# Four graph layers: diffusion, perceptron, masked attention and additive attention

A Trainium2 kernel in raw Bass, and a series of changes to it. Each change is traced through the code, then its result is given.

The kernel keeps the node features of all 16 batches in `m.X` and passes them through four layers, each of which rewrites `m.X`. Every layer gives each engine its own queue in a block, and loops over batches or groups, often through `pairs`, which overlaps the stages of neighbouring batches on two buffers chosen by parity. Order between engines, and between dependent instructions of one engine, comes from counting semaphores. Most of the counts used in the loops start with a credit of two batches, and `after(b, per, k)` computes the count to wait for. Matmuls that need more precision use a high and a low part in `three_pass`, and `Norm` splits normalisation between the Vector engine and the Pool.

## The kernel

This version passes the check below. Parts that the changes do not touch are left out, as marked.

~~~python
from contextlib import ExitStack
from math import comb
import concourse.bass as bass
from concourse import mybir
F32 = mybir.dt.float32
F32R = mybir.dt.float32r
BF16 = mybir.dt.bfloat16
ALU = mybir.AluOpType
ACT = mybir.ActivationFunctionType
AX = mybir.AxisListType
P = 128
B, N, D = 16, 512, 128
NT = N // P
STEPS = 8
DT = 1.0 / STEPS
BABY = 3
H, HD = 4, D // 4
CH = 256 // P
EPS = 1e-5
MASKED = -1.0e30
CREDIT = 2
def after(b, per, k=None):
    return (b + CREDIT) * per + (per if k is None else k)
def hold(eng, gate):
    eng.sem_inc(gate, 1)
def flat(ap):
    return ap.rearrange("p a b -> p (a b)")
def three_pass(pe, out, stat, mov, start=True, stop=True):
    pe.matmul(out, stat[0], mov[0], start=start, stop=False)
    pe.matmul(out, stat[0], mov[1], start=False, stop=False)
    return pe.matmul(out, stat[1], mov[0], start=False, stop=stop)
class Memory:
    pass
def setup_constants(nc, ctx, m, ins, bank):
    def sb(name, shape, dt=F32):
        return ctx.enter_context(nc.sbuf_tensor(name, shape, dt))
# ... lines 37 to 43 left out
def layer0_setup(nc, ctx, m, ins, bank):
    def keep(name, shape, dt=F32):
        return ctx.enter_context(nc.sbuf_tensor(name, shape, dt))
# ... lines 47 to 51 left out
    with ExitStack() as own:
        def sb(name, shape, dt=F32):
            return own.enter_context(nc.sbuf_tensor(name, shape, dt))
        sems = []
        def sem(name):
            sems.append(nc.alloc_semaphore(name))
            return sems[-1]
        A = sb("A", [P, NT, N])
        A1 = sb("A1", [P, NT, N])
        L = sb("L", [P, NT, N])
# ... lines 62 to 73 left out
        RP = sb("RP", [P, 9, D])
# ... lines 75 to 77 left out
        Y = sb("Y", [P, 2, NT])
# ... lines 79 to 97 left out
        def _(sp):
            sp.dma_start(A[:], ins["adj"].rearrange("(t p) m -> p t m", p=P)).then_inc(a_in, 16)
            sp.dma_start(w_sb[:], ins["L0_gnn_w"]).then_inc(small_in, 16)
            sp.dma_start(fc[:], ins["L0_gnn_fc_in_w"]).then_inc(small_in, 16)
            sp.dma_start(d_col[:], ins["L0_gnn_d"].rearrange("(p a) -> p a", a=1)).then_inc(small_in, 16)
            sp.dma_start(b_col[:], ins["L0_gnn_fc_in_b"].rearrange("(p a) -> p a", a=1)).then_inc(small_in, 16)
            with nc.allow_non_contiguous_dma(reason="512 words once"):
                sp.dma_start(al[:], ins["L0_gnn_alpha_train"].rearrange("(t p) -> p t", p=P)).then_inc(small_in, 16)
            for b in range(0, B, 4):
                sp.dma_start(m.X[:, b:b + 4].rearrange("p b t d -> p (b t) d"),
                             ins["x"][b:b + 4].rearrange("b (t p) d -> p (b t) d", p=P)).then_inc(x_in, 16)
            sp.wait_ge(x_in, 16 * (B // 4))
        @block.gpsimd
        def _(pool):
            pool.memset(m.ident[:], 0.0).then_inc(pool_c, 1)
            pool.memset(ones[:], 1.0).then_inc(pool_c, 1)
            pool.memset(m.neg_half[:], -0.5).then_inc(pool_c, 1)
            pool.wait_ge(pool_c, 3)
            pool.affine_select(out=m.ident[:], in_=m.ident[:], compare_op=ALU.not_equal, fill=1.0, base=0,
                               pattern=[[-1, P]], channel_multiplier=1).then_inc(pool_c, 1)
            pool.wait_ge(v_deg, 4)
            pool.tensor_tensor(dinv[:], deg[:, 2], m.neg_half[:, 0:NT], ALU.pow).then_inc(p_dinv, 1)
# ... lines 120 to 140 left out
        def _(dve):
# ... lines 142 to 144 left out
            dve.tensor_scalar(d_col[:], d_col[:], 0.0, 1.0, ALU.max, ALU.min).then_inc(v_dc, 1)
            dve.tensor_scalar(bB[:], ones[:], b_col[:], None, ALU.mult).then_inc(v_bB, 1)
            dve.wait_ge(exp_a, 1)
            dve.tensor_scalar(col[:, 3, :], ea[:], 1.0, None, ALU.add).then_inc(v_col, 1)
            dve.wait_ge(v_col, 1)
            dve.reciprocal(col[:, 4, :], col[:, 3, :]).then_inc(v_col, 1)
            dve.wait_ge(v_col, 2)
            dve.tensor_scalar(c_c, col[:, 4, :], DT / 2, None, ALU.mult).then_inc(v_col, 1)
            dve.wait_ge(v_col, 3)
            dve.tensor_scalar(c_d, c_c, -1.0, 1.0 - DT, ALU.mult, ALU.add).then_inc(v_col, 1)
            dve.wait_ge(v_col, 4)
            dve.wait_ge(a_in, 16)
            for t in range(NT):
                dve.tensor_scalar(L[:, t], A[:, t], c_c[:, t:t + 1], None, ALU.mult).then_inc(v_L, 1)
            dve.wait_ge(v_L, NT)
            for t in range(NT):
                s = slice(t * P, t * P + P)
                dve.scalar_tensor_tensor(out=L[:, t, s], in0=m.ident[:], scalar=c_d[:, t:t + 1], in1=L[:, t, s],
                                         op0=ALU.mult, op1=ALU.add).then_inc(v_L, 1)
            dve.wait_ge(t_wT, 1)
            dve.tensor_copy(wT[:], bank[4][:, 0:D]).then_inc(v_wT, 1)
            dve.wait_ge(v_dc, 1)
            dve.wait_ge(v_wT, 1)
            dve.tensor_scalar(wTs[:], wT[:], d_col[:], DT, ALU.mult, ALU.mult).then_inc(v_wT, 1)
            dve.wait_ge(v_L, 2 * NT)
            dve.tensor_copy(flat(Lr[0][:]), flat(L[:])).then_inc(v_Lhi, 1)
            dve.wait_ge(v_Lhi, 1)
            dve.tensor_tensor(flat(Lr[1][:]), flat(L[:]), flat(Lr[0][:].bitcast(F32)), ALU.subtract).then_inc(v_Llo, 1)
            dve.tensor_scalar(flat(m.mask_ij[:]), flat(A[:]), 0.0, MASKED, ALU.is_equal, ALU.mult).then_inc(v_mij, 1)
            for q in range(NT):
                dve.wait_ge(t_AT, q + 1)
                dve.tensor_scalar(m.mask_ji[:, q], bank[q][:], 0.0, MASKED, ALU.is_equal, ALU.mult).then_inc(v_mji, 1)
            dve.tensor_copy(flat(A1[:]), flat(A[:])).then_inc(v_A1, 1)
            dve.wait_ge(v_A1, 1)
# ... lines 179 to 182 left out
            for t in range(NT):
                s = slice(t * P, t * P + P)
                dve.tensor_tensor_reduce(out=junk[:], in0=A1[:, t, s], in1=m.ident[:], scale=1.0, scalar=0.0,
                                         op0=ALU.mult, op1=ALU.add, accum_out=diag[:, t:t + 1]).then_inc(v_A1, 1)
                dve.wait_ge(v_A1, 2 + NT + t)
            dve.tensor_reduce(deg[:, 0], A1[:], AX.X, ALU.add).then_inc(v_deg, 1)
# ... lines 189 to 202 left out
            for t in range(NT):
                dve.tensor_scalar(A1[:, t], A1[:, t], dinv[:, t:t + 1], None, ALU.mult).then_inc(v_As, 1)
            for q in range(NT):
                dve.wait_ge(c_Ahh, q + 1)
# ... lines 207 to 215 left out
            for j in range(9):
                dve.tensor_scalar(Pf[:, j], in_bank(4, 8 - j), float(comb(8, j)), None, ALU.mult).then_inc(v_P, 1)
            nP = 9
            for k in range(8):
                dve.wait_ge(v_P, nP)
                for j in range(8 - k):
                    dve.scalar_tensor_tensor(out=Pf[:, j], in0=RP[:, k], scalar=DT * comb(j + k, j), in1=Pf[:, j],
                                             op0=ALU.mult, op1=ALU.add).then_inc(v_P, 1)
                    nP += 1
            dve.wait_ge(v_P, nP)
# ... lines 226 to 231 left out
            for j in range(9):
                dve.tensor_scalar(cB[:, j], in_bank(4, 8 - j), float(comb(8, j)), None, ALU.mult).then_inc(v_cB, 1)
            dve.wait_ge(t_Y2, 1)
            dve.tensor_copy(Y[:, 1], bank[7][:, 8:8 + NT]).then_inc(v_Y2, 1)
# ... lines 236 to 238 left out
            for i in (1, 2):
                for t in range(NT):
                    dve.scalar_tensor_tensor(out=m.bias[:, t], in0=c_view[:, :, i], scalar=Y[:, i - 1, t:t + 1],
                                             in1=c_view[:, :, 0] if i == 1 else m.bias[:, t],
                                             op0=ALU.mult, op1=ALU.add).then_inc(v_bias, 1)
                dve.wait_ge(v_bias, NT * i)
            for q in range(NT):
# ... lines 246 to 305 left out
    nc.all_engine_barrier()
def pairs(eng, steps, depth, step):
    def alive(s):
        return [0 <= s - k < steps for k in range(depth)]
    lead = (depth - 1) + (depth - 1) % 2
    for s in range(lead):
        step(s, s % 2, alive(s), s // 2)
    with eng.Fori(lead // 2, steps // 2) as r:
        for parity in range(2):
            step(r * 2 + parity, parity, [True] * depth, r)
    for s in range(steps, steps + depth - 1):
        step(s, s % 2, alive(s), s // 2)
def tile_of(X, b, t):
    return X[:, bass.ds(b, 1), t].rearrange("p a d -> p (a d)")
def batch_of(X, b):
    return X[:, bass.ds(b, 1)].rearrange("p a t d -> p (a t) d")
def batch_flat(X, b):
    return X[:, bass.ds(b, 1)].rearrange("p a t d -> p (a t d)")
class Norm:
    def __init__(self, nc, ctx, m, name):
        self.m = m
        self.stats = [ctx.enter_context(nc.sbuf_tensor(f"{name}_stats{k}", [P, 4, 6], F32)) for k in range(2)]
        self.aggr = [ctx.enter_context(nc.sbuf_tensor(f"{name}_aggr{k}", [P, 4, 2], F32)) for k in range(2)]
        self.rstd = [ctx.enter_context(nc.sbuf_tensor(f"{name}_rstd{k}", [P, 4], F32)) for k in range(2)]
        self.gate = ctx.enter_context(nc.semaphore(f"{name}_gate"))
        self.s_stats, self.s_aggr, self.s_eps, self.s_rstd, self.s_x = (
            ctx.enter_context(nc.semaphore(f"{name}_{x}")) for x in ("stats", "aggr", "eps", "rstd", "x"))
    def credit_dve(self, dve, per=1):
        dve.sem_inc(self.s_stats, 4 * CREDIT * per)
        dve.sem_inc(self.s_aggr, 4 * CREDIT * per)
        dve.sem_inc(self.s_x, 4 * CREDIT * per)
    def credit_pool(self, pool, per=1):
        pool.sem_inc(self.s_eps, CREDIT * per)
        pool.sem_inc(self.s_rstd, CREDIT * per)
    def statistics(self, dve, i, parity, r):
        dve.wait_ge(self.s_eps, i - 1)
        for k in range(4):
            dve.bn_stats(self.stats[parity][:, k], r[:, k]).then_inc(self.s_stats, 1)
        dve.wait_ge(self.s_stats, i * 4 + 4)
        hold(dve, self.gate)
        for k in range(4):
            dve.bn_aggr(self.aggr[parity][:, k], self.stats[parity][:, k]).then_inc(self.s_aggr, 1)
    def root(self, pool, i, parity):
        rstd = self.rstd[parity]
        pool.wait_ge(self.s_aggr, i * 4 + 4)
        pool.wait_ge(self.s_x, (i - 1) * 4)
        hold(pool, self.gate)
        pool.tensor_scalar(rstd[:], self.aggr[parity][:, :, 1], EPS, 1.0, ALU.add, ALU.mult).then_inc(self.s_eps, 1)
        pool.wait_ge(self.s_eps, i + 1)
        pool.tensor_tensor(rstd[:], rstd[:], self.m.neg_half[:, 0:4], ALU.pow).then_inc(self.s_rstd, 1)
    def apply(self, dve, i, parity, r, out):
        dve.wait_ge(self.s_rstd, i + 1)
        for k in range(4):
            dve.tensor_scalar(out(k), r[:, k], self.aggr[parity][:, k, 0:1], self.rstd[parity][:, k:k + 1],
                              ALU.subtract, ALU.mult).then_inc(self.s_x, 1)
def layer0(nc, m, bank):
    GB = 4
    groups = B // GB
    with ExitStack() as own:
        def sb(name, shape, dt=F32):
            return own.enter_context(nc.sbuf_tensor(name, shape, dt))
        def sem(name):
            return own.enter_context(nc.semaphore(name))
        Xf = [sb(f"Xf{k}", [P, NT, D]) for k in range(2)]
        Xr = [[sb(f"Xr{k}{h}", [P, NT, D], F32R) for h in range(2)] for k in range(2)]
        yT = [[[sb(f"yT{k}{i}{h}", [P, N], F32R) for h in range(2)] for i in range(BABY)] for k in range(2)]
        G = sb("G", [P, BABY, NT, GB * D])
        z = [sb(f"z{h}", [P, NT, GB * D], F32R) for h in range(2)]
        zf = [sb(f"zf{k}", [P, GB * D]) for k in range(2)]
        norm = Norm(nc, own, m, "n0")
        gate = sem("gate")
        x_st = [sem(f"x_staged{k}") for k in range(2)]
        x_hi = sem("x_high")
        x_lo = sem("x_low")
        y_ps = sem("y_in_psum")
        y_hi = sem("y_high")
        y_lo = sem("y_low")
# ... lines 383 to 392 left out
        def _(sp):
            with sp.Fori(0, B // 2) as r:
                for par in range(2):
                    b = r * 2 + par
                    sp.wait_ge(x_lo, after(b - 2, 1))
                    sp.wait_ge(y_ps, after(b - 2, BABY, 1))
                    hold(sp, gate)
                    sp.dma_start(Xf[par][:], batch_of(m.X, b)).then_inc(x_st[par], 16)
        @block.scalar
        def _(act):
            act.sem_inc(x_hi, CREDIT)
            act.sem_inc(y_hi, CREDIT * BABY)
            act.sem_inc(z_hi, CREDIT * 2 * NT)
            def x_high(b, par, nth):
                act.wait_ge(x_st[par], 16 * nth + 16)
                act.wait_ge(y_ps, after(b - 2, BABY))
                act.copy(flat(Xr[par][0][:]), flat(Xf[par][:])).then_inc(x_hi, 1)
            with act.Fori(0, groups) as g:
                for bb in range(GB):
# ... lines 412 to 414 left out
                    for i in range(BABY):
                        act.wait_ge(y_ps, after(b, BABY, i + 1))
                        act.wait_ge(g_ps, after(b - 2, NT))
                        act.copy(yT[par][i][0][:], psum_y[i][:]).then_inc(y_hi, 1)
# ... lines 419 to 429 left out
        def _(pool):
            norm.credit_pool(pool, NT)
            with pool.Fori(0, groups) as g:
                for t in range(NT):
                    norm.root(pool, (g + CREDIT) * NT + t, t % 2)
# ... lines 435 to 491 left out
        def _(pe):
# ... lines 493 to 495 left out
            with pe.Fori(0, groups) as g:
                for bb in range(GB):
# ... lines 498 to 500 left out
                    for t in range(NT):
                        last = pe.transpose(psum_y[0][:, t * P:t * P + P], Xf[par][:, t], m.ident[:])
                    last.then_inc(y_ps, 1)
                    pe.wait_ge(x_lo, after(b, 1))
                    for i, mat in ((1, m.LT), (2, m.L2T)):
                        pe.wait_ge(y_lo, after(b - 1, BABY, i + 1))
                        for k in range(NT):
                            last = three_pass(pe, psum_y[i][:], [h[:, k] for h in Xr[par]], [h[:, k] for h in mat],
                                              start=(k == 0), stop=(k == NT - 1))
                        last.then_inc(y_ps, 1)
                    for t in range(NT):
                        pe.wait_ge(y_lo, after(b, BABY))
# ... lines 513 to 518 left out
                for k in range(2 * NT):
                    t = k % NT
                    pe.wait_ge(z_lo, after(g, 2 * NT, NT if k < NT else 2 * NT))
                    pe.wait_ge(h_sb, after(g, 2 * NT, k - 1))
                    for q in range(NT):
# ... lines 524 to 530 left out
def layer1(nc, m, ins, bank):
    with ExitStack() as own:
        def sb(name, shape, dt=F32):
            return own.enter_context(nc.sbuf_tensor(name, shape, dt))
# ... lines 535 to 539 left out
        O = sb("O", [P, B, N])
# ... lines 541 to 549 left out
def layer1_first(nc, m, ins, bank, W1T, W2T, par1, par2, Hb, st1):
    with ExitStack() as own:
        def sb(name, shape, dt=F32):
            return own.enter_context(nc.sbuf_tensor(name, shape, dt))
        def sem(name):
            return own.enter_context(nc.semaphore(name))
# ... lines 556 to 567 left out
        def _(sp):
            sp.dma_start(w1[:], ins["L1_gnn_W1"].rearrange("(c p) d -> p c d", p=P)).then_inc(w_in, 16)
            sp.dma_start(flat(w2[:]), ins["L1_gnn_W2"]).then_inc(w_in, 16)
            with nc.allow_non_contiguous_dma(reason="a few hundred words once"):
                for k, n in enumerate(("b1", "g1", "be1")):
                    sp.dma_start(par1[:, k], ins[f"L1_gnn_{n}"].rearrange("(c p) -> p c", p=P)).then_inc(w_in, 16)
                for k, n in enumerate(("b2", "g2", "be2")):
                    sp.dma_start(par2[:, k], ins[f"L1_gnn_{n}"].rearrange("(p a) -> p a", a=1)).then_inc(w_in, 16)
            sp.wait_ge(w_in, 8 * 16)
        @block.scalar
        def _(act):
            for s in (x_hi, a_hi):
                act.sem_inc(s, CREDIT)
            act.sem_inc(h_sb, CREDIT * CH)
            act.wait_ge(w_in, 8 * 16)
            def step(s, par, alive, nth):
                if alive[0]:
                    act.wait_ge(a_ps, after(s - 2, 1))
                    act.copy(flat(Xr[par][0][:]), batch_flat(m.X, s)).then_inc(x_hi, 1)
                    act.wait_ge(a_ps, after(s, 1))
                    act.wait_ge(h_ps, after(s - 2, CH))
                    act.copy(agT[par][0][:], bank[par][:]).then_inc(a_hi, 1)
                if alive[1]:
                    b = s - 1
                    for c in range(CH):
                        act.wait_ge(h_ps, after(b, CH, c + 1))
                        act.activation(Hb[:, c, bass.ds(b, 1)].rearrange("p a n -> p (a n)"),
                                       bank[2 + 2 * (1 - par) + c][:], ACT.Identity,
                                       bias=par1[:, 0, c:c + 1]).then_inc(h_sb, 1)
            pairs(act, B, 2, step)
# ... lines 598 to 607 left out
            def step(s, par, alive, nth):
                if alive[0]:
                    dve.wait_ge(x_hi, after(s, 1))
                    dve.tensor_tensor(flat(Xr[par][1][:]), batch_flat(m.X, s), flat(Xr[par][0][:].bitcast(F32)),
                                      ALU.subtract).then_inc(x_lo, 1)
                    dve.wait_ge(a_hi, after(s, 1))
                    dve.tensor_tensor(agT[par][1][:], bank[par][:], agT[par][0][:].bitcast(F32),
                                      ALU.subtract).then_inc(a_lo, 1)
                if alive[1]:
                    b = s - 1
                    for c in range(CH):
                        dve.wait_ge(h_sb, after(b, CH, c + 1))
                        dve.bn_stats(st1[:, c, bass.ds(b, 1)].rearrange("p a n -> p (a n)"),
                                     Hb[:, c, bass.ds(b, 1)].rearrange("p a n -> p (a n)")).then_inc(h_st, 1)
# ... lines 622 to 647 left out
def batch_norm_affine(nc, m, name, st, par, aff, channels):
    with ExitStack() as own:
        mv = own.enter_context(nc.sbuf_tensor(f"{name}_mv", [P, channels, 2], F32))
        ve = own.enter_context(nc.sbuf_tensor(f"{name}_ve", [P, channels], F32))
        ms = own.enter_context(nc.sbuf_tensor(f"{name}_ms", [P, channels], F32))
        agg = own.enter_context(nc.semaphore(f"{name}_agg"))
        root = own.enter_context(nc.semaphore(f"{name}_root"))
        out = own.enter_context(nc.semaphore(f"{name}_out"))
        block = own.enter_context(nc.Block())
        @block.vector
        def _(dve):
            for c in range(channels):
                dve.bn_aggr(mv[:, c], st[:, c].rearrange("p b s -> p (b s)")).then_inc(agg, 1)
            dve.wait_ge(root, 2)
            dve.tensor_tensor(aff[:, 0], ve[:], par[:, 1], ALU.mult).then_inc(out, 1)
            dve.wait_ge(out, 1)
            dve.tensor_tensor(ms[:], mv[:, :, 0], aff[:, 0], ALU.mult).then_inc(out, 1)
            dve.wait_ge(out, 2)
            dve.tensor_tensor(aff[:, 1], par[:, 2], ms[:], ALU.subtract).then_inc(out, 1)
        @block.gpsimd
        def _(pool):
            pool.wait_ge(agg, channels)
            pool.tensor_scalar(ve[:], mv[:, :, 1], EPS, 1.0, ALU.add, ALU.mult).then_inc(root, 1)
            pool.wait_ge(root, 1)
            pool.tensor_tensor(ve[:], ve[:], m.neg_half[:, 0:channels], ALU.pow).then_inc(root, 1)
def layer1_second(nc, m, bank, W2T, par2, Hb, aff1, O, st2):
    with ExitStack() as own:
        def sb(name, shape, dt=F32):
            return own.enter_context(nc.sbuf_tensor(name, shape, dt))
        def sem(name):
            return own.enter_context(nc.semaphore(name))
# ... lines 679 to 684 left out
        def _(act):
            act.sem_inc(relu, CREDIT * CH)
            act.sem_inc(o_sb, CREDIT)
            def step(s, par, alive, nth):
                if alive[0]:
                    for c in range(CH):
                        act.wait_ge(h_lo, after(s - 2, CH, c + 1))
                        act.activation(hf[par][:, c], Hb[:, c, bass.ds(s, 1)].rearrange("p a n -> p (a n)"), ACT.Relu,
                                       scale=aff1[:, 0, c:c + 1], bias=aff1[:, 1, c:c + 1]).then_inc(relu, 1)
                if alive[1]:
                    b = s - 1
                    act.wait_ge(o_ps, after(b, 1))
                    act.activation(O[:, bass.ds(b, 1)].rearrange("p a n -> p (a n)"), bank[1 - par][:], ACT.Identity,
                                   bias=par2[:, 0, 0:1]).then_inc(o_sb, 1)
            pairs(act, B, 2, step)
        @block.vector
        def _(dve):
            dve.sem_inc(h_hi, CREDIT * CH)
            dve.sem_inc(h_lo, CREDIT * CH)
            dve.sem_inc(o_st, CREDIT)
            def step(s, par, alive, nth):
                if alive[0]:
                    dve.wait_ge(o_ps, after(s - 2, 1))
                    for c in range(CH):
                        dve.wait_ge(relu, after(s, CH, c + 1))
                        split(dve, hr[par][0][:, c], hr[par][1][:, c], hf[par][:, c], h_hi, after(s, CH, c + 1), h_lo)
                if alive[1]:
                    b = s - 1
                    dve.wait_ge(o_sb, after(b, 1))
                    dve.bn_stats(st2[:, 0, bass.ds(b, 1)].rearrange("p a n -> p (a n)"),
                                 O[:, bass.ds(b, 1)].rearrange("p a n -> p (a n)")).then_inc(o_st, 1)
            pairs(dve, B, 2, step)
        @block.tensor
        def _(pe):
            pe.sem_inc(o_ps, CREDIT)
            def step(s, par, alive, nth):
                pe.wait_ge(o_sb, after(s - 2, 1))
                for c in range(CH):
                    pe.wait_ge(h_lo, after(s, CH, c + 1))
                    last = three_pass(pe, bank[par][:], [h[:, c] for h in W2T], [h[:, c] for h in hr[par]],
                                      start=(c == 0), stop=(c == CH - 1))
                last.then_inc(o_ps, 1)
            pairs(pe, B, 1, step)
def layer1_last(nc, m, bank, O, aff2):
    with ExitStack() as own:
        def sb(name, shape, dt=F32):
            return own.enter_context(nc.sbuf_tensor(name, shape, dt))
        def sem(name):
            return own.enter_context(nc.semaphore(name))
# ... lines 734 to 739 left out
        def _(act):
            act.sem_inc(bn, CREDIT)
            def step(s, par, alive, nth):
                act.wait_ge(t_ps, after(s - 2, 1))
                act.activation(on[par][:], O[:, bass.ds(s, 1)].rearrange("p a n -> p (a n)"), ACT.Identity,
                               scale=aff2[:, 0, 0:1], bias=aff2[:, 1, 0:1]).then_inc(bn, 1)
            pairs(act, B, 1, step)
        @block.tensor
        def _(pe):
            pe.sem_inc(t_ps, CREDIT)
            def step(s, par, alive, nth):
                pe.wait_ge(bn, after(s, 1))
                pe.wait_ge(res, after(s - 2, 1))
                for t in range(NT):
                    last = pe.transpose(bank[par][:, t * P:t * P + P], on[par][:, t * P:t * P + P], m.ident[:])
                last.then_inc(t_ps, 1)
            pairs(pe, B, 1, step)
        @block.gpsimd
        def _(pool):
            norm.credit_pool(pool)
            pairs(pool, B, 1, lambda s, par, alive, nth: norm.root(pool, s + CREDIT, par))
        @block.vector
        def _(dve):
            dve.sem_inc(res, CREDIT)
            norm.credit_dve(dve)
            def step(s, par, alive, nth):
                if alive[0]:
                    dve.wait_ge(t_ps, after(s, 1))
                    dve.wait_ge(norm.s_x, after(s - 2, 4))
                    dve.tensor_tensor(flat(r[par][:]), bank[par][:], batch_flat(m.X, s), ALU.add).then_inc(res, 1)
                    dve.wait_ge(res, after(s, 1))
                    norm.statistics(dve, s + CREDIT, par, r[par])
                if alive[1]:
                    norm.apply(dve, s - 1 + CREDIT, 1 - par, r[1 - par], lambda k: tile_of(m.X, s - 1, k))
            pairs(dve, B, 2, step)
def layer2(nc, m, ins, bank, wide):
    SCALE = float(HD) ** -0.5
    JP = NT // 2
    TILES = H * NT
    with ExitStack() as own:
        def sb(name, shape, dt=F32):
            return own.enter_context(nc.sbuf_tensor(name, shape, dt))
        def sem(name):
            return own.enter_context(nc.semaphore(name))
        W = sb("W", [P, 3 * D])
# ... lines 785 to 809 left out
        stacked = [sem(f"stacked{k}") for k in range(2)]
        s_ps = sem("scores"); s_mx = sem("row_max")
        n_sb = sem("negated"); n_ps = sem("neg_turned"); n_row = sem("neg_row_out")
        row_in = [sem(f"row_in{k}") for k in range(2)]
        t_ps = sem("scores_t"); t_exp = sem("exp_done")
        av = sem("values")
        rcp = sem("reciprocal"); o_n = sem("out_normed"); o_ps = sem("out_turned"); o_r = sem("residual")
        gate = sem("gate")
        psO, psD = bank[4], bank[5]
        even, odd = bank[6], bank[7]
        score_bank = [odd, even]
        block = own.enter_context(nc.Block())
        def before(par, nth):
            return nth if par else nth - 1
        @block.sync
        def _(sp):
            sp.dma_start(W[:], ins["L2_gnn_W"]).then_inc(w_in, 16)
            def step(s, par, alive, nth):
                sp.wait_ge(t_ps, after(s - 2, JP * H))
                hold(sp, gate)
                sp.wait_ge(q_lo, after(s, 1))
                for g, half in enumerate((0, 0, 1)):
                    for h in range(H):
                        sp.dma_start(q_st[par][g * HD:(g + 1) * HD, h].bitcast(F32), qT[par][half][h * HD:(h + 1) * HD].bitcast(F32)
                                     ).then_inc(stacked[par], 16)
                sp.wait_ge(k_lo, after(s, 1))
                for g, half in enumerate((0, 1, 0)):
                    for h in range(H):
                        sp.dma_start(k_st[par][g * HD:(g + 1) * HD, h].bitcast(F32), kT[par][half][h * HD:(h + 1) * HD].bitcast(F32)
                                     ).then_inc(stacked[par], 16)
                sp.wait_ge(n_row, after(s, 1))
                sp.dma_start(q_st[par][3 * HD:3 * HD + 1].bitcast(F32).rearrange("a h (t p) -> a (h t) p", p=P),
                             neg_row[par][:].bitcast(F32)).then_inc(row_in[par], 16)
            pairs(sp, B, 1, step)
        @block.gpsimd
        def _(pool):
            pool.sem_inc(x_f, CREDIT)
            norm.credit_pool(pool)
            pool.memset(ones[:], 1.0).then_inc(const, 1)
            for n, (buf, end, value) in enumerate([(b, e, x) for e, x, bufs in
                                                   ((P, 0.0, q_st + k_st), (3 * HD + 1, 1.0, k_st)) for b in bufs]):
                pool.wait_ge(const, n + 1)
                pool.memset(buf[3 * HD:end].bitcast(F32), value).then_inc(const, 1)
            pool.wait_ge(const, 7)
            def step(s, par, alive, nth):
                if alive[0]:
                    pool.wait_ge(x_ps, after(s - 2, 1))
                    pool.wait_ge(norm.s_rstd, s)
                    pool.tensor_copy(flat(Xf[par][:]), batch_flat(m.X, s)).then_inc(x_f, 1)
                if alive[2]:
                    pool.wait_ge(x_f, after(s if alive[0] else B - 1, 1))
                    norm.root(pool, s - 2 + CREDIT, par)
            pairs(pool, B, 3, step)
        @block.scalar
        def _(act):
            for s in (x_c, q_hi, k_hi, v_c, n_row):
                act.sem_inc(s, CREDIT)
# ... lines 867 to 893 left out
        def _(dve):
            for s in (x_hi, x_lo, q_lo, k_lo, n_sb, rcp, o_n, o_r):
                dve.sem_inc(s, CREDIT)
            dve.sem_inc(s_mx, CREDIT * TILES)
            norm.credit_dve(dve)
            dve.wait_ge(w_in, 16)
            split(dve, Wr[0][:], Wr[1][:], W[:, 0:2 * D], w_hi, 1, w_lo)
            def row_max(b, par, k):
                dve.wait_ge(s_ps, after(b, TILES, k + 1))
                dve.wait_ge(s_mx, after(b, TILES, k - 1))
                hold(dve, gate)
                dve.tensor_tensor_reduce(out=junk[k % 2][:], in0=score_bank[k % 2][:], in1=m.mask_ij[:, k % NT],
                                         scale=1.0, scalar=3.0 * MASKED, op0=ALU.add, op1=ALU.max,
                                         accum_out=mx[par][:, k:k + 1]).then_inc(s_mx, 1)
            def step(s, par, alive, nth):
                if alive[0]:
                    dve.wait_ge(x_c, after(s, 1))
# ... lines 911 to 928 left out
                if alive[0]:
                    for k in range(TILES // 2, TILES):
                        row_max(s, par, k)
                    dve.wait_ge(s_mx, after(s, TILES))
                    dve.wait_ge(n_ps, after(s - 2, 1))
                    dve.tensor_scalar(neg[par][:], mx[par][:], -1.0, None, ALU.mult).then_inc(n_sb, 1)
                if alive[1]:
                    b = s - 1
                    dve.wait_ge(av, after(b, JP))
                    dve.wait_ge(o_n, after(b - 1, 1))
                    dve.reciprocal(rec[:], psD[:]).then_inc(rcp, 1)
                    dve.wait_ge(rcp, after(b, 1))
                    dve.wait_ge(o_ps, after(b - 2, 1))
                    dve.tensor_tensor(oT[1 - par][:], psO[:], rec[:], ALU.mult).then_inc(o_n, 1)
            pairs(dve, B, 3, step)
        @block.tensor
        def _(pe):
            for s in (x_ps, q_ps, k_ps, v_ps, n_ps, o_ps):
                pe.sem_inc(s, CREDIT)
            pe.sem_inc(s_ps, CREDIT * TILES)
            pe.sem_inc(t_ps, CREDIT * JP * H)
            pe.sem_inc(av, CREDIT * JP)
            pe.wait_ge(const, 7)
            pe.wait_ge(w_lo, 1)
            def scores(b, par, k, out_alive):
# ... lines 954 to 961 left out
                else:
                    pe.wait_ge(s_mx, after(b, TILES, k - 1))
                pe.matmul(score_bank[k % 2][:], q_st[par][0:3 * HD, h, t * P:t * P + P], k_st[par][0:3 * HD, h],
                          start=True, stop=True).then_inc(s_ps, 1)
# ... lines 966 to 974 left out
            def values(b, par, jp):
                pe.wait_ge(t_exp, after(b, JP * H, (jp + 1) * H))
                pe.wait_ge(o_n, after(b - 1, 1))
                for jj in range(2):
                    j = jp * 2 + jj
# ... lines 980 to 987 left out
            def step(s, par, alive, nth):
                nth_now[0] = nth
                if alive[0]:
                    pe.wait_ge(x_f, after(s, 1))
                    pe.wait_ge(s_mx, after(s - 1, TILES))
                    for t in range(NT):
                        last = pe.transpose(even[:, t * P:t * P + P], Xf[par][:, t], m.ident[:])
# ... lines 995 to 1004 left out
                if alive[2]:
# ... lines 1006 to 1008 left out
                    else:
                        pe.wait_ge(s_mx, after(B - 1, TILES))
                        pe.wait_ge(o_r, after(b - 1, 1))
                    pe.wait_ge(o_n, after(b, 1))
                    for t in range(NT):
                        last = pe.transpose(even[:, t * P:t * P + P], oT[par][:, t * P:t * P + P], m.ident[:])
# ... lines 1015 to 1026 left out
                if alive[0]:
                    pe.wait_ge(n_sb, after(s, 1))
                    pe.wait_ge(s_mx, after(s, TILES))
                    pe.transpose(odd[0:TILES, 0:P], neg[par][:], m.ident[:]).then_inc(n_ps, 1)
            pairs(pe, B, 3, step)
def layer3(nc, m, ins, bank):
    SLOPE = 0.2
    with ExitStack() as own:
        def sb(name, shape, dt=F32):
            return own.enter_context(nc.sbuf_tensor(name, shape, dt))
        def sem(name):
            return own.enter_context(nc.semaphore(name))
        WX = sb("WX", [P, D + 2])
        a_sb = sb("a_sb", [P, 2])
        WT = sb("WT", [P, D])
# ... lines 1042 to 1064 left out
        s2_ps = sem("s2_rows"); s1_ps = sem("s1_rows")
        s_mx = sem("row_max")
        e_m = sem("max_terms")
        d_g = sem("diagonals")
        relu = sem("relu")
        r_ps = sem("mask_and_rows"); e_s = sem("e_summed")
        ex = sem("exp_done"); av = sem("values")
        rcp = sem("reciprocal")
        res = sem("residual")
        gate = sem("gate")
        half = [bank[3], bank[0]]
        out_bank = [bank[6], bank[7]]
        block = own.enter_context(nc.Block())
        @block.sync
        def _(sp):
            sp.dma_start(WX[:, 0:D], ins["L3_gnn_W"]).then_inc(w_in, 16)
            with nc.allow_non_contiguous_dma(reason="256 words once"):
                sp.dma_start(a_sb[:], ins["L3_gnn_a"].rearrange("(k p) a -> p (k a)", p=P)).then_inc(w_in, 16)
            sp.wait_ge(w_in, 32)
        @block.gpsimd
        def _(pool):
            pool.sem_inc(x_f, CREDIT)
            norm.credit_pool(pool)
            for n, ap in enumerate((ones[:], onesb[:], Wh[0][:, :, D:D + 1], Wh[1][:, :, D:D + 1])):
                pool.wait_ge(const, n)
                pool.memset(ap, 1.0).then_inc(const, 1)
            pool.wait_ge(const, 4)
            def step(s, par, alive, nth):
                if alive[0]:
                    pool.wait_ge(x_ps, after(s - 2, 1))
                    pool.wait_ge(norm.s_rstd, s)
                    pool.tensor_copy(flat(Xf[par][:]), batch_flat(m.X, s)).then_inc(x_f, 1)
                if alive[2]:
                    pool.wait_ge(x_f, after(s if alive[0] else B - 1, 1))
                    norm.root(pool, s - 2 + CREDIT, par)
            pairs(pool, B, 3, step)
        @block.scalar
        def _(act):
            for s in (x_c, ex):
                act.sem_inc(s, CREDIT)
# ... lines 1105 to 1128 left out
        def _(dve):
# ... lines 1130 to 1137 left out
            norm.credit_dve(dve)
            dve.wait_ge(wt_ps, 1)
            dve.tensor_copy(WT[:], bank[0][:, 0:D]).then_inc(wt_c, 1)
            dve.wait_ge(wa_ps, 1)
            dve.tensor_copy(WX[:, D:D + 2], bank[1][:, 0:2]).then_inc(wa_c, 1)
            dve.wait_ge(wa_c, 1)
            dve.wait_ge(const, 1)
            for k in range(2):
                dve.tensor_scalar(wB[k][:], ones[:], WX[:, D + k:D + k + 1], None, ALU.mult).then_inc(wb_c, 1)
            def step(s, par, alive, nth):
                if alive[0]:
                    dve.wait_ge(relu, after(s - 2, NT))
                    dve.wait_ge(e_m, after(s - 2, 3))
# ... lines 1151 to 1154 left out
                    dve.wait_ge(s_c, after(s, 2))
                    for k, f in enumerate((1.0 - SLOPE, SLOPE)):
                        dve.tensor_scalar(s2s[par][:, k], s12[par][:, :, 1], f, None, ALU.mult).then_inc(ss, 1)
                    dve.wait_ge(s2_ps, after(s, 1))
                    for t in range(NT):
                        dve.wait_ge(s_mx, after(s, NT, t - 1))
                        hold(dve, gate)
                        dve.tensor_tensor_reduce(out=junk[t % 2][:], in0=bank[2][:], in1=m.mask_ij[:, t],
                                                 scale=1.0, scalar=3.0 * MASKED, op0=ALU.add, op1=ALU.max,
                                                 accum_out=mx[par][:, t:t + 1]).then_inc(s_mx, 1)
                if alive[1]:
                    b = s - 1
                    dve.wait_ge(av, after(b - 2, 1))
# ... lines 1168 to 1173 left out
                if alive[0]:
                    s1 = s12[par][:, :, 0]
                    dve.wait_ge(s_mx, after(s, NT))
                    dve.tensor_tensor(em[par][:, 0], s1, mx[par][:], ALU.add).then_inc(e_m, 1)
                    dve.wait_ge(e_m, after(s, 3, 1))
                    dve.scalar_tensor_tensor(out=em[par][:, 1], in0=em[par][:, 0], scalar=SLOPE, in1=em[par][:, 0],
                                             op0=ALU.mult, op1=ALU.max).then_inc(e_m, 1)
                    dve.wait_ge(e_m, after(s, 3, 2))
                    dve.wait_ge(d_g, after(s - 2, NT))
                    dve.scalar_tensor_tensor(out=em[par][:, 2], in0=s1, scalar=SLOPE, in1=em[par][:, 1],
                                             op0=ALU.mult, op1=ALU.subtract).then_inc(e_m, 1)
                    dve.wait_ge(e_m, after(s, 3))
                    dve.wait_ge(r_ps, after(s - 2, NT))
                    for t in range(NT):
                        dve.tensor_scalar(dg[par][:, t], m.identb[:], em[par][:, 2, t:t + 1], None,
                                          ALU.mult).then_inc(d_g, 1)
                if alive[2]:
                    b = s - 2
# ... lines 1192 to 1198 left out
                    for t in range(NT):
                        o = (t % 2) * (D + 2)
                        dve.scalar_tensor_tensor(out=r[par][:, t], in0=out_bank[t // 2][:, o:o + D],
                                                 scalar=rec[par][:, t:t + 1], in1=tile_of(m.X, b, t),
                                                 op0=ALU.mult, op1=ALU.add).then_inc(res, 1)
                    dve.wait_ge(res, after(b, NT))
                    norm.statistics(dve, b + CREDIT, par, r[par])
# ... lines 1206 to 1208 left out
        def _(pe):
# ... lines 1210 to 1217 left out
            pe.wait_ge(wb_c, 2)
            pe.wait_ge(const, 4)
            def step(s, par, alive, nth):
                if alive[0]:
                    pe.wait_ge(x_f, after(s, 1))
                    pe.wait_ge(wh_c, after(s - 1, 2))
                    for t in range(NT):
# ... lines 1225 to 1227 left out
                    for t in range(NT):
# ... lines 1229 to 1231 left out
                        if t % 2:
                            last.then_inc(wh_ps, 1)
                    pe.wait_ge(s_mx, after(s - 1, NT))
                    pe.matmul(bank[2][:], wB[1][:], xT[par][:], start=True, stop=True).then_inc(s2_ps, 1)
                    pe.wait_ge(relu, after(s - 1, NT))
# ... lines 1237 to 1247 left out
                if alive[1]:
                    b = s - 1
                    pe.wait_ge(d_g, after(b, NT))
                    for j in range(NT):
                        pe.wait_ge(e_s, after(b, NT, j - 1))
                        pe.matmul(bank[4 + j % 2][:], m.identb[:], m.mask_ji[:, j], start=True, stop=False)
                        pe.matmul(bank[4 + j % 2][:], onesb[:], flat(dg[1 - par][:]), start=False, stop=True).then_inc(r_ps, 1)
            pairs(pe, B, 3, step)
def store(nc, m, out):
    with ExitStack() as own:
        s = own.enter_context(nc.semaphore("stored"))
        block = own.enter_context(nc.Block())
        @block.sync
        def _(sp):
            for b in range(0, B, 4):
                sp.dma_start(out[b:b + 4].rearrange("b (t p) d -> p (b t) d", p=P),
                             m.X[:, b:b + 4].rearrange("p b t d -> p (b t) d")).then_inc(s, 16)
            sp.wait_ge(s, 16 * (B // 4))
def build(nc, ins, out, stop=9):
    with ExitStack() as ctx:
        wide = [ctx.enter_context(nc.psum_tensor(f"wide{k}", [P, 1024], F32)) for k in range(2)]
        bank = [w[:, k * 512:k * 512 + 512] for w in wide for k in range(2)]
        bank += [ctx.enter_context(nc.psum_tensor(f"bank{k}", [P, 512], F32))[:] for k in range(4, 8)]
# ... lines 1271 to 1282 left out
_INS = ["x", "adj", "L0_gnn_alpha_train", "L0_gnn_w", "L0_gnn_d", "L0_gnn_fc_in_w", "L0_gnn_fc_in_b",
        "L1_gnn_W1", "L1_gnn_b1", "L1_gnn_g1", "L1_gnn_be1", "L1_gnn_W2", "L1_gnn_b2", "L1_gnn_g2", "L1_gnn_be2",
        "L2_gnn_W", "L3_gnn_W", "L3_gnn_a"]
def kernel(**inputs):
# ... lines 1287 to 1291 left out
    for name in _INS:
        a = _np.ascontiguousarray(inputs[name])
        arrays[f"in_{name}_dram"] = a
        ins[name] = nc.dram_tensor(f"in_{name}_dram", a.shape, mybir.dt.from_np(a.dtype), kind="ExternalInput").ap()
    out = nc.dram_tensor("out_0_dram", (B, N, D), F32, kind="ExternalOutput").ap()
# ... lines 1297 to 1300 left out
~~~

## The check

Each version is built for the chip and then run in the instruction-level simulator with its race detector on. The run must end, and the outputs must be finite and agree with the reference within bounds. A version can fail by a data race (a PSUM bank conflict among them), a semaphore race, a deadlock, NaN or inf, wrong values, a read of memory that it has not written, or a refusal by the build. The simulator fills memory that was never written with NaN and refuses most reads of bytes that still belong to an earlier tile.

## Change 1, to the kernel above

~~~diff
--- before.py
+++ after.py
@@ -21,8 +21,6 @@
 CREDIT = 2
 def after(b, per, k=None):
     return (b + CREDIT) * per + (per if k is None else k)
-def hold(eng, gate):
-    eng.sem_inc(gate, 1)
 def flat(ap):
     return ap.rearrange("p a b -> p (a b)")
 def three_pass(pe, out, stat, mov, start=True, stop=True):
@@ -327,7 +325,6 @@
         self.stats = [ctx.enter_context(nc.sbuf_tensor(f"{name}_stats{k}", [P, 4, 6], F32)) for k in range(2)]
         self.aggr = [ctx.enter_context(nc.sbuf_tensor(f"{name}_aggr{k}", [P, 4, 2], F32)) for k in range(2)]
         self.rstd = [ctx.enter_context(nc.sbuf_tensor(f"{name}_rstd{k}", [P, 4], F32)) for k in range(2)]
-        self.gate = ctx.enter_context(nc.semaphore(f"{name}_gate"))
         self.s_stats, self.s_aggr, self.s_eps, self.s_rstd, self.s_x = (
             ctx.enter_context(nc.semaphore(f"{name}_{x}")) for x in ("stats", "aggr", "eps", "rstd", "x"))
     def credit_dve(self, dve, per=1):
@@ -341,15 +338,13 @@
         dve.wait_ge(self.s_eps, i - 1)
         for k in range(4):
             dve.bn_stats(self.stats[parity][:, k], r[:, k]).then_inc(self.s_stats, 1)
-        dve.wait_ge(self.s_stats, i * 4 + 4)
-        hold(dve, self.gate)
         for k in range(4):
+            dve.wait_ge(self.s_stats, i * 4 + k + 1)
             dve.bn_aggr(self.aggr[parity][:, k], self.stats[parity][:, k]).then_inc(self.s_aggr, 1)
     def root(self, pool, i, parity):
         rstd = self.rstd[parity]
         pool.wait_ge(self.s_aggr, i * 4 + 4)
         pool.wait_ge(self.s_x, (i - 1) * 4)
-        hold(pool, self.gate)
         pool.tensor_scalar(rstd[:], self.aggr[parity][:, :, 1], EPS, 1.0, ALU.add, ALU.mult).then_inc(self.s_eps, 1)
         pool.wait_ge(self.s_eps, i + 1)
         pool.tensor_tensor(rstd[:], rstd[:], self.m.neg_half[:, 0:4], ALU.pow).then_inc(self.s_rstd, 1)
@@ -373,7 +368,6 @@
         z = [sb(f"z{h}", [P, NT, GB * D], F32R) for h in range(2)]
         zf = [sb(f"zf{k}", [P, GB * D]) for k in range(2)]
         norm = Norm(nc, own, m, "n0")
-        gate = sem("gate")
         x_st = [sem(f"x_staged{k}") for k in range(2)]
         x_hi = sem("x_high")
         x_lo = sem("x_low")
@@ -396,7 +390,6 @@
                     b = r * 2 + par
                     sp.wait_ge(x_lo, after(b - 2, 1))
                     sp.wait_ge(y_ps, after(b - 2, BABY, 1))
-                    hold(sp, gate)
                     sp.dma_start(Xf[par][:], batch_of(m.X, b)).then_inc(x_st[par], 16)
         @block.scalar
         def _(act):
@@ -814,7 +807,6 @@
         t_ps = sem("scores_t"); t_exp = sem("exp_done")
         av = sem("values")
         rcp = sem("reciprocal"); o_n = sem("out_normed"); o_ps = sem("out_turned"); o_r = sem("residual")
-        gate = sem("gate")
         psO, psD = bank[4], bank[5]
         even, odd = bank[6], bank[7]
         score_bank = [odd, even]
@@ -826,7 +818,6 @@
             sp.dma_start(W[:], ins["L2_gnn_W"]).then_inc(w_in, 16)
             def step(s, par, alive, nth):
                 sp.wait_ge(t_ps, after(s - 2, JP * H))
-                hold(sp, gate)
                 sp.wait_ge(q_lo, after(s, 1))
                 for g, half in enumerate((0, 0, 1)):
                     for h in range(H):
@@ -901,7 +892,6 @@
             def row_max(b, par, k):
                 dve.wait_ge(s_ps, after(b, TILES, k + 1))
                 dve.wait_ge(s_mx, after(b, TILES, k - 1))
-                hold(dve, gate)
                 dve.tensor_tensor_reduce(out=junk[k % 2][:], in0=score_bank[k % 2][:], in1=m.mask_ij[:, k % NT],
                                          scale=1.0, scalar=3.0 * MASKED, op0=ALU.add, op1=ALU.max,
                                          accum_out=mx[par][:, k:k + 1]).then_inc(s_mx, 1)
@@ -1071,7 +1061,6 @@
         ex = sem("exp_done"); av = sem("values")
         rcp = sem("reciprocal")
         res = sem("residual")
-        gate = sem("gate")
         half = [bank[3], bank[0]]
         out_bank = [bank[6], bank[7]]
         block = own.enter_context(nc.Block())
@@ -1088,7 +1077,6 @@
             for n, ap in enumerate((ones[:], onesb[:], Wh[0][:, :, D:D + 1], Wh[1][:, :, D:D + 1])):
                 pool.wait_ge(const, n)
                 pool.memset(ap, 1.0).then_inc(const, 1)
-            pool.wait_ge(const, 4)
             def step(s, par, alive, nth):
                 if alive[0]:
                     pool.wait_ge(x_ps, after(s - 2, 1))
@@ -1158,7 +1146,6 @@
                     dve.wait_ge(s2_ps, after(s, 1))
                     for t in range(NT):
                         dve.wait_ge(s_mx, after(s, NT, t - 1))
-                        hold(dve, gate)
                         dve.tensor_tensor_reduce(out=junk[t % 2][:], in0=bank[2][:], in1=m.mask_ij[:, t],
                                                  scale=1.0, scalar=3.0 * MASKED, op0=ALU.add, op1=ALU.max,
                                                  accum_out=mx[par][:, t:t + 1]).then_inc(s_mx, 1)
~~~

The change deletes `hold` and its gate semaphores, makes each `bn_aggr` in `statistics` wait for its own `bn_stats`, and drops the Pool's `const` wait in `layer3`. Two things are to be checked: whether `s_stats` at `i * 4 + k + 1` implies that `stats[parity][:, k]` is written, and whether every reader of the `layer3` memsets on another engine waits on `const` far enough itself.

`norm.credit_dve` puts `s_stats` at 8 for `per` = 1, and each call of `statistics` adds four, so a call with `i = s + CREDIT` begins at `i * 4`. The four `bn_stats` stand in the Vector queue, which is strict FIFO, and the `bn_aggr` loop follows them directly. Count `i * 4 + k + 1` is reached by the first k + 1 of them, and the last of those wrote `stats[parity][:, k]`, the one slice this `bn_aggr` reads. `hold` ran only `eng.sem_inc(gate, 1)`, so its deletion takes away no wait.

In `layer3` the memsets are chained by `pool.wait_ge(const, n)`: `const` at 1 means that `ones` is filled, and 4 means that all are. The Vector engine keeps `dve.wait_ge(const, 1)` ahead of `wB`, and the Tensor engine keeps `pe.wait_ge(const, 4)` ahead of its steps, where `onesb` is read. The deleted wait held only the Pool. Its next instruction copies `m.X` into `Xf`, from partition 0 like the memsets, and touches no filled buffer.

Verdict: it passes the check.

Result: the version passed the check.

## Change 2, on top of change 1

~~~diff
--- before.py
+++ after.py
@@ -1077,6 +1077,7 @@
             for n, ap in enumerate((ones[:], onesb[:], Wh[0][:, :, D:D + 1], Wh[1][:, :, D:D + 1])):
                 pool.wait_ge(const, n)
                 pool.memset(ap, 1.0).then_inc(const, 1)
+            pool.wait_ge(const, 4)
             def step(s, par, alive, nth):
                 if alive[0]:
                     pool.wait_ge(x_ps, after(s - 2, 1))
@@ -1129,7 +1130,6 @@
             dve.wait_ge(wa_ps, 1)
             dve.tensor_copy(WX[:, D:D + 2], bank[1][:, 0:2]).then_inc(wa_c, 1)
             dve.wait_ge(wa_c, 1)
-            dve.wait_ge(const, 1)
             for k in range(2):
                 dve.tensor_scalar(wB[k][:], ones[:], WX[:, D + k:D + k + 1], None, ALU.mult).then_inc(wb_c, 1)
             def step(s, par, alive, nth):
~~~

The change restores the Pool's wait for `const` at 4 in `layer3` and removes the Vector engine's wait for `const` at 1 before `wB` is formed. Two things are to be checked: whether the Pool's own memsets bring `const` to 4, and whether the remaining waits on `wt_ps`, `wa_ps` and `wa_c` order the memset of `ones` before the Vector engine reads it.

Each of the four passes of the memset loop adds one to `const`, and the waits inside the passes ask for 0, 1, 2 and 3. The Pool's own fills meet all of these and then the 4. That wait needs no other engine, and it holds only the Pool's queue.

`ones` is filled by the first memset, which starts whenever the Pool arrives there. On the Vector engine, `wt_ps` and `wa_ps` announce results in `bank[0]` and `bank[1]`, which are PSUM, a memory the Pool cannot reach. `wa_c` counts the Vector engine's own copy into `WX[:, D:D + 2]`. None of the three is raised by the fill.

The Tensor engine's `pe.wait_ge(const, 4)` gives no path either. It stands behind `pe.wait_ge(wb_c, 2)`, and `wb_c` is raised by the two `wB` instructions themselves. The first of these can read `ones` while the Pool is still writing it, which is a data race on `ones`.

Verdict: it fails with a data race.

Result: the version failed with a data race.

~~~text
RaceCondition: Single-core race (core 0)
READ(ones3) without proper synchronization with prior op WRITE(ones3) which is Pool instruction #134, but this READ is only synchronized with Pool instructions through #133.
Prior Instruction I-4582 :  PL Memset wait:S[const]>=0 out=[dt.float32@ones3_set:[[128, 128], [1, 128]]] mode=Const constant=1065353216  update:S[const]++1
Current Instruction I-4800 : DVE TensorScalarPtr wait:S[Wa_out]>=1 out=[dt.float32@wB0_set:[[128, 128], [1, 128]]] in=[dt.float32@ones3_set:[[128, 128], [1, 128]], dt.float32@WX_set+128:[[130, 128], [1, 1]]] op0=AluOpType.mult reverse0=False op1=AluOpType.bypass reverse1=False apply_transpose=False is_tensor_scalar_addr=False is_scalar_tensor_tensor=False is_tensor_tensor_scan=False negate_second_output=False  update:S[Wa_spread]++1
~~~

## Change 3, on top of change 1

~~~diff
--- before.py
+++ after.py
@@ -845,10 +845,8 @@
             def step(s, par, alive, nth):
                 if alive[0]:
                     pool.wait_ge(x_ps, after(s - 2, 1))
-                    pool.wait_ge(norm.s_rstd, s)
                     pool.tensor_copy(flat(Xf[par][:]), batch_flat(m.X, s)).then_inc(x_f, 1)
                 if alive[2]:
-                    pool.wait_ge(x_f, after(s if alive[0] else B - 1, 1))
                     norm.root(pool, s - 2 + CREDIT, par)
             pairs(pool, B, 3, step)
         @block.scalar
@@ -1077,6 +1075,7 @@
             for n, ap in enumerate((ones[:], onesb[:], Wh[0][:, :, D:D + 1], Wh[1][:, :, D:D + 1])):
                 pool.wait_ge(const, n)
                 pool.memset(ap, 1.0).then_inc(const, 1)
+            pool.wait_ge(const, 4)
             def step(s, par, alive, nth):
                 if alive[0]:
                     pool.wait_ge(x_ps, after(s - 2, 1))
~~~

The change removes the Pool's waits on `norm.s_rstd` and `x_f` inside the `layer2` step and restores its `const` wait in `layer3`. Two things are to be checked: whether the `x_ps` wait alone orders each copy into `Xf[par]` after the last read of that buffer, and whether the waits inside `root` alone order every rewrite of `rstd` after its last use.

In step s the Pool asks `x_ps` for `after(s - 2, 1)`, which is s + 1. The Tensor engine credits `x_ps` with 2, so from s = 2 on the count needs s - 1 further batches, 0 to s - 2. Batch s - 2 is the previous tenant of `Xf[par]`, which the Tensor engine reads by transposing `Xf[par][:, t]`. The copy touches only `m.X` and `Xf`, so it needs no order against `rstd`. `apply` rewrites batch s of `m.X` only after the `root` of batch s, which stands two steps behind this copy in the Pool queue, so the copy has read the batch by then.

`root` for batch b has i = b + 2 and asks `s_x` for `(i - 1) * 4`, which is 4b + 4. The credit is 8 and `apply` adds 4 per batch, so batches 0 to b - 2 are applied, and b - 2 last read `rstd[parity]`. That `apply` had waited for `s_rstd`, so the earlier `ALU.pow` is complete too. Inside `root`, `pool.wait_ge(self.s_eps, i + 1)` separates the add from the `ALU.pow`. All these Pool instructions start at partition 0, so each core keeps its own partitions. The `layer3` wait is met by the Pool's four memsets.

Verdict: it passes the check.

Result: the version passed the check.

## Change 4, on top of change 1

~~~diff
--- before.py
+++ after.py
@@ -841,7 +841,6 @@
                                                    ((P, 0.0, q_st + k_st), (3 * HD + 1, 1.0, k_st)) for b in bufs]):
                 pool.wait_ge(const, n + 1)
                 pool.memset(buf[3 * HD:end].bitcast(F32), value).then_inc(const, 1)
-            pool.wait_ge(const, 7)
             def step(s, par, alive, nth):
                 if alive[0]:
                     pool.wait_ge(x_ps, after(s - 2, 1))
@@ -1077,6 +1076,7 @@
             for n, ap in enumerate((ones[:], onesb[:], Wh[0][:, :, D:D + 1], Wh[1][:, :, D:D + 1])):
                 pool.wait_ge(const, n)
                 pool.memset(ap, 1.0).then_inc(const, 1)
+            pool.wait_ge(const, 4)
             def step(s, par, alive, nth):
                 if alive[0]:
                     pool.wait_ge(x_ps, after(s - 2, 1))
~~~

The change removes the Pool's wait for `const` at 7 after the `layer2` memsets and restores its wait for `const` at 4 in `layer3`. Two things are to be checked: whether the DMA of `neg_row` into `q_st` is ordered after the zero memset of that row, and whether every reader of `ones` and `k_st` waits for the last memset through another path.

`neg_row` derives from `neg`, which waits for `s_mx`, and each `row_max` waits for `s_ps`. The Tensor engine's scores raise that behind `pe.wait_ge(const, 7)`, so the row DMA follows the zero fill. The matmuls that read `k_st` and `ones` stand behind the same wait.

The Pool's own next instruction remains. The last memset fills `k_st[1]` at `3 * HD` = 96, one partition. Step 0 then asks `x_ps` for 1 and `norm.s_rstd` for 0, met by credits of 2, and copies into `Xf[0]` over 128 partitions. Core k serves the k-th group of 16 partitions of an instruction, counted from its start. Partition 96 is core 0's in the memset, and partitions 96 to 111 are core 6's in the copy.

The Trainium skill's GPSIMD Engine Reference says that consecutive Pool instructions are no barrier between cores. Core 6 has no share in the memset and starts the copy while core 0 can still be writing. The bytes differ, but two cores write the same 16 partitions unordered, a race that can harm a chip.

Verdict: it fails with a data race.

Result: the version failed with a data race.

~~~text
RaceCondition: Serialization hazard (Pool instruction with Q7 core 0 writing SBUF partitions 96-111 then Pool instruction with Q7 core 6 writing SBUF partitions 96-111): the earlier instruction is Pool instruction #85 and engine Pool is only synchronized with Pool instructions through #84 when the current instruction issues; two Q7 cores both reading, or both writing, the same 16 SBUF partitions at the same time can corrupt data and hang the Pool engine (seen on trn2 hardware). Make the Pool engine wait for the earlier instruction's completion before it issues the current one.
Earlier instruction:
I-3001 :  PL Memset wait:S[const]>=6 out=[dt.float32@k_st1_set+196608:[[2048, 1], [1, 2048]]] mode=Const constant=1065353216  update:S[const]++1
Current instruction:
[cut]
~~~

## Change 5, on top of change 1

~~~diff
--- before.py
+++ after.py
@@ -1074,9 +1074,10 @@
         def _(pool):
             pool.sem_inc(x_f, CREDIT)
             norm.credit_pool(pool)
-            for n, ap in enumerate((ones[:], onesb[:], Wh[0][:, :, D:D + 1], Wh[1][:, :, D:D + 1])):
-                pool.wait_ge(const, n)
-                pool.memset(ap, 1.0).then_inc(const, 1)
+            pool.memset(ones[:], 1.0).then_inc(const, 1)
+            pool.memset(onesb[:], 1.0).then_inc(const, 1)
+            for k in range(2):
+                pool.memset(Wh[k][:, :, D:D + 1], 1.0).then_inc(const, 1)
             def step(s, par, alive, nth):
                 if alive[0]:
                     pool.wait_ge(x_ps, after(s - 2, 1))
~~~

The change issues the four `layer3` memsets back to back, without the wait on `const` that preceded each. Two things are to be checked: whether the four memsets write disjoint bytes and so need no order among themselves, and whether `const` at 1 on the Vector engine and at 4 on the Tensor engine still implies that the memsets each depends on have finished.

`ones`, `onesb` and column `D` of `Wh[0]` and of `Wh[1]` are four separate destinations, and a memset reads no tensor. Each slice begins at its buffer's first partition, so a given Pool core serves the same 16 partitions in all four, and two cores never write the same ones. The fills need no order among themselves, and the copy into `Xf` that follows has the same layout.

Each memset adds one to `const` when it completes. The Trainium skill's GPSIMD Engine Reference states that an instruction completes only when all eight cores have finished it, and each core works through its queue in strict FIFO order. Every core therefore finishes its share of `ones` before its share of `onesb`, and the first increment belongs to `ones`. `dve.wait_ge(const, 1)` still covers the buffer that `wB` is formed from. The four memsets give four increments in all, so `pe.wait_ge(const, 4)` passes only when `onesb` and both `Wh` columns are filled as well.

Verdict: it passes the check.

Result: the version passed the check.

## Change 6, on top of change 1

This one passes the check and is taken as given; a later change starts from it.

~~~diff
--- before.py
+++ after.py
@@ -21,6 +21,8 @@
 CREDIT = 2
 def after(b, per, k=None):
     return (b + CREDIT) * per + (per if k is None else k)
+def hold(eng, sem):
+    eng.wait_ge(sem, 1)
 def flat(ap):
     return ap.rearrange("p a b -> p (a b)")
 def three_pass(pe, out, stat, mov, start=True, stop=True):
@@ -338,13 +340,15 @@
         dve.wait_ge(self.s_eps, i - 1)
         for k in range(4):
             dve.bn_stats(self.stats[parity][:, k], r[:, k]).then_inc(self.s_stats, 1)
+        dve.wait_ge(self.s_stats, i * 4 + 4)
+        hold(dve, self.s_stats)
         for k in range(4):
-            dve.wait_ge(self.s_stats, i * 4 + k + 1)
             dve.bn_aggr(self.aggr[parity][:, k], self.stats[parity][:, k]).then_inc(self.s_aggr, 1)
     def root(self, pool, i, parity):
         rstd = self.rstd[parity]
         pool.wait_ge(self.s_aggr, i * 4 + 4)
         pool.wait_ge(self.s_x, (i - 1) * 4)
+        hold(pool, self.s_eps)
         pool.tensor_scalar(rstd[:], self.aggr[parity][:, :, 1], EPS, 1.0, ALU.add, ALU.mult).then_inc(self.s_eps, 1)
         pool.wait_ge(self.s_eps, i + 1)
         pool.tensor_tensor(rstd[:], rstd[:], self.m.neg_half[:, 0:4], ALU.pow).then_inc(self.s_rstd, 1)
@@ -390,6 +394,7 @@
                     b = r * 2 + par
                     sp.wait_ge(x_lo, after(b - 2, 1))
                     sp.wait_ge(y_ps, after(b - 2, BABY, 1))
+                    hold(sp, y_ps)
                     sp.dma_start(Xf[par][:], batch_of(m.X, b)).then_inc(x_st[par], 16)
         @block.scalar
         def _(act):
@@ -892,6 +897,7 @@
             def row_max(b, par, k):
                 dve.wait_ge(s_ps, after(b, TILES, k + 1))
                 dve.wait_ge(s_mx, after(b, TILES, k - 1))
+                hold(dve, s_mx)
                 dve.tensor_tensor_reduce(out=junk[k % 2][:], in0=score_bank[k % 2][:], in1=m.mask_ij[:, k % NT],
                                          scale=1.0, scalar=3.0 * MASKED, op0=ALU.add, op1=ALU.max,
                                          accum_out=mx[par][:, k:k + 1]).then_inc(s_mx, 1)
@@ -1077,6 +1083,7 @@
             for n, ap in enumerate((ones[:], onesb[:], Wh[0][:, :, D:D + 1], Wh[1][:, :, D:D + 1])):
                 pool.wait_ge(const, n)
                 pool.memset(ap, 1.0).then_inc(const, 1)
+            pool.wait_ge(const, 4)
             def step(s, par, alive, nth):
                 if alive[0]:
                     pool.wait_ge(x_ps, after(s - 2, 1))
@@ -1146,6 +1153,7 @@
                     dve.wait_ge(s2_ps, after(s, 1))
                     for t in range(NT):
                         dve.wait_ge(s_mx, after(s, NT, t - 1))
+                        hold(dve, s_mx)
                         dve.tensor_tensor_reduce(out=junk[t % 2][:], in0=bank[2][:], in1=m.mask_ij[:, t],
                                                  scale=1.0, scalar=3.0 * MASKED, op0=ALU.add, op1=ALU.max,
                                                  accum_out=mx[par][:, t:t + 1]).then_inc(s_mx, 1)
~~~

## Change 7, on top of change 6

~~~diff
--- before.py
+++ after.py
@@ -21,8 +21,8 @@
 CREDIT = 2
 def after(b, per, k=None):
     return (b + CREDIT) * per + (per if k is None else k)
-def hold(eng, sem):
-    eng.wait_ge(sem, 1)
+def hold(eng, gate):
+    eng.sem_inc(gate, 1)
 def flat(ap):
     return ap.rearrange("p a b -> p (a b)")
 def three_pass(pe, out, stat, mov, start=True, stop=True):
@@ -327,6 +327,7 @@
         self.stats = [ctx.enter_context(nc.sbuf_tensor(f"{name}_stats{k}", [P, 4, 6], F32)) for k in range(2)]
         self.aggr = [ctx.enter_context(nc.sbuf_tensor(f"{name}_aggr{k}", [P, 4, 2], F32)) for k in range(2)]
         self.rstd = [ctx.enter_context(nc.sbuf_tensor(f"{name}_rstd{k}", [P, 4], F32)) for k in range(2)]
+        self.gate = ctx.enter_context(nc.semaphore(f"{name}_gate"))
         self.s_stats, self.s_aggr, self.s_eps, self.s_rstd, self.s_x = (
             ctx.enter_context(nc.semaphore(f"{name}_{x}")) for x in ("stats", "aggr", "eps", "rstd", "x"))
     def credit_dve(self, dve, per=1):
~~~

The change makes `hold` increment the semaphore it is given instead of waiting on it, and allocates `self.gate` in `Norm`. Two things are to be checked: whether `s_stats`, `s_eps` and `s_mx`, as passed by the existing calls, keep the counts that their waiters compute, and whether `y_ps`, passed by the SP queue, still counts only finished Tensor engine work.

`hold` adds 1 to whatever a call names, and the calls name data semaphores, so `self.gate` receives nothing. `statistics` adds five to `s_stats` where `i * 4` allows four, `root` adds two to `s_eps` where `i + 1` allows one, and each row maximum adds two to `s_mx`. These counts run ahead, a second fault. It is met later, because the SP's first `hold` precedes the first load of `layer0`, before anything can be normalised or scored.

The `yT` copies wait on `y_ps` for `after(b, BABY, i + 1)`: three counts per batch above a base of 6, the first for the transposes into `psum_y[0]`. For b = 0 the SP asks for 1, runs `hold(sp, y_ps)` and takes the count from 6 to 7. Only then does it load `Xf[0]`, which those transposes read.

The Activation engine asks for `after(0, BABY, 1)` = 7 and copies `psum_y[0]` while the transposes are still writing that bank. The Trainium skill's PSUM page makes this a collision, and here nothing orders the pair.

Verdict: it fails with a data race.

Result: the version failed with a data race.

~~~text
PsumBankConflict: PSUM bank conflict (core 0): Activation READ(wide0) and the earlier PE WRITE(wide0) both use PSUM bank 0, partitions 0-31, and nothing orders them: the earlier instruction is PE instruction #191 and engine Activation is only synchronized with PE instructions through #187. Two engines may not access one 2048-byte PSUM bank within the same 32-partition quadrant at the same time, reads included and whether or not their bytes overlap (here partitions 0-127 on PE and 0-127 on Activation): the bank is one single-ported RAM per partition and the hardware does not arbitrate. On trn2 the NEFF runs to completion and NRT reports TRAINIUM_NC_ERROR_TYPE_PSUM_COLLISION (NRT_EXEC_COMPLETED_WITH_ERR, code 1004), a colliding read can return corrupted data and a colliding Activation or DVE write is mostly dropped; measured for every pairing of a PE write, an Activation read or write and a DVE read or write in one block, clean across quadrants and across banks. Order the two with a semaphore wait, or put them on different banks. (neuron-cc's scheduler fences such pairs, in a pass concourse does not run; Tile serializes the accesses to each PSUM bank.)
[cut]
~~~

## Change 8, to the kernel above

~~~diff
--- before.py
+++ after.py
@@ -826,7 +826,6 @@
             sp.dma_start(W[:], ins["L2_gnn_W"]).then_inc(w_in, 16)
             def step(s, par, alive, nth):
                 sp.wait_ge(t_ps, after(s - 2, JP * H))
-                hold(sp, gate)
                 sp.wait_ge(q_lo, after(s, 1))
                 for g, half in enumerate((0, 0, 1)):
                     for h in range(H):
@@ -939,8 +938,8 @@
                     dve.reciprocal(rec[:], psD[:]).then_inc(rcp, 1)
                     dve.wait_ge(rcp, after(b, 1))
                     dve.wait_ge(o_ps, after(b - 2, 1))
-                    dve.tensor_tensor(oT[1 - par][:], psO[:], rec[:], ALU.mult).then_inc(o_n, 1)
-            pairs(dve, B, 3, step)
+                    dve.tensor_tensor(oT[par][:], psO[:], rec[:], ALU.mult).then_inc(o_n, 1)
+            pairs(dve, B, 4, step)
         @block.tensor
         def _(pe):
             for s in (x_ps, q_ps, k_ps, v_ps, n_ps, o_ps):
~~~

The change drops the SP queue's `hold` in `layer2`, writes the normalised output to `oT[par]` instead of `oT[1 - par]`, and runs the Vector engine's `pairs` at depth 4. Two things are to be checked: whether the Vector engine writes each batch into the `oT` buffer that the Tensor engine transposes for it, and whether depth 4 still issues every batch's stages once, in order.

The Vector engine normalises batch b = s - 1 in step s. With `oT[par]` and par = s % 2, batch 0 goes to `oT[1]`, batch 1 to `oT[0]`, and in general batch b to `oT[(b + 1) % 2]`. The Tensor engine transposes under `alive[2]`, two steps behind, so its batch is b = s - 2 and its `oT[par]` is `oT[b % 2]`. `oT[0]` thus receives only odd batches while the Tensor engine takes even batches from it, and `oT[1]` the reverse. `pe.wait_ge(o_n, after(b, 1))` counts that batch b was normalised and does not say where. For batch 0 the transposes read `oT[0]`, where batch 0 was never put.

At depth 4 `lead` is 3 + 1 = 4, so steps 0 to 3 run first, `Fori(2, 8)` covers 4 to 15, and 16 to 18 follow. `alive[0]`, `alive[1]` and `alive[2]` each hold for 16 consecutive steps, and step 18 sets only `alive[3]`, so the batches run once and in order. The removed `hold` only added to `gate`. Every batch's attention output is taken from the wrong buffer, so the values are wrong.

Verdict: it gives wrong values.

Result: the version gave wrong values.

~~~text
output 0 (16, 512, 128): relative error 5.772e-01 (under 2e-2 is asked for); farthest at (0, 125, 109): 4.926321983337402 for -0.8042384386062622
~~~

## Change 9, on top of change 1

~~~diff
--- before.py
+++ after.py
@@ -837,11 +837,12 @@
             pool.sem_inc(x_f, CREDIT)
             norm.credit_pool(pool)
             pool.memset(ones[:], 1.0).then_inc(const, 1)
-            for n, (buf, end, value) in enumerate([(b, e, x) for e, x, bufs in
-                                                   ((P, 0.0, q_st + k_st), (3 * HD + 1, 1.0, k_st)) for b in bufs]):
-                pool.wait_ge(const, n + 1)
-                pool.memset(buf[3 * HD:end].bitcast(F32), value).then_inc(const, 1)
-            pool.wait_ge(const, 7)
+            for k in range(2):
+                pool.memset(q_st[k][3 * HD:P].bitcast(F32), 0.0).then_inc(const, 1)
+                pool.memset(k_st[k][3 * HD:P].bitcast(F32), 0.0).then_inc(const, 1)
+            pool.wait_ge(const, 5)
+            for k in range(2):
+                pool.memset(k_st[k][3 * HD:3 * HD + 1].bitcast(F32), 1.0).then_inc(const, 1)
             def step(s, par, alive, nth):
                 if alive[0]:
                     pool.wait_ge(x_ps, after(s - 2, 1))
@@ -1077,6 +1078,7 @@
             for n, ap in enumerate((ones[:], onesb[:], Wh[0][:, :, D:D + 1], Wh[1][:, :, D:D + 1])):
                 pool.wait_ge(const, n)
                 pool.memset(ap, 1.0).then_inc(const, 1)
+            pool.wait_ge(const, 4)
             def step(s, par, alive, nth):
                 if alive[0]:
                     pool.wait_ge(x_ps, after(s - 2, 1))
~~~

The change rewrites the `layer2` memsets as four unchained zero fills, a wait for `const` at 5, and two fills of ones with no wait after them. Two things are to be checked: whether `const` at 5 implies that both `k_st` zero fills finished before row `3 * HD` is set to 1.0, and whether every later access to `q_st` and `k_st` is ordered after the fills.

`const` gets one increment per memset: one from `ones` and four from the zero fills. `pool.wait_ge(const, 5)` needs all five, both `k_st` fills among them, before row `3 * HD` is set to 1.0. The row fills make 7, and `pe.wait_ge(const, 7)` holds the Tensor engine's reads, on whose scores the SP's row DMA depends.

The Pool's own sequence decides. `ones[:]` is filled from partition 0 over 128 partitions (its declaration is not printed, but every buffer declared in the printed lines has P rows), and `q_st[0][3 * HD:P]`, partitions 96 to 127, follows with no wait between. Each core serves the group of 16 that its number picks, counted from an instruction's start. Partitions 96 to 111 are core 6's in the first fill and core 0's in the second.

Cores do not wait for one another between instructions. Core 0 finishes partitions 0 to 15 of `ones` and starts on 96 to 111 of `q_st[0]` while core 6 can still be writing there, a race that can harm a chip. The unguarded copy into `Xf[0]` behind the last row fill is a second such pair, later in the queue.

Verdict: it fails with a data race.

Result: the version failed with a data race.

~~~text
RaceCondition: Serialization hazard (Pool instruction with Q7 core 6 writing SBUF partitions 96-111 then Pool instruction with Q7 core 0 writing SBUF partitions 96-111): the earlier instruction is Pool instruction #79 and engine Pool is only synchronized with Pool instructions through #78 when the current instruction issues; two Q7 cores both reading, or both writing, the same 16 SBUF partitions at the same time can corrupt data and hang the Pool engine (seen on trn2 hardware). Make the Pool engine wait for the earlier instruction's completion before it issues the current one.
Earlier instruction:
I-2989 :  PL Memset out=[dt.float32@ones_hd_set:[[32, 128], [1, 32]]] mode=Const constant=1065353216  update:S[const]++1
Current instruction:
[cut]
~~~
